# A change to a kernel

A Trainium2 kernel in raw Bass. Each change is traced through the code before it is run; then its result is given, and at the end why.

## The inputs

From the reference program:

~~~python
kernel_name = 'mk_prb_d1_jaxref_r4_3e92ba'
~~~

The reference program's inputs, by name, type and shape:

~~~text
L0_attn_u: float32 [16, 1024, 256]
L0_attn_in_proj_w: float32 [1156, 256]
L0_attn_conv_w: float32 [640, 4]
L0_attn_conv_b: float32 [640]
L0_attn_dt_bias: float32 [4]
L0_attn_A_log: float32 [4]
L0_attn_D: float32 [4]
L0_attn_x_norm_w: float32 [256]
L0_attn_x_norm_b: float32 [256]
L0_attn_rms_w: float32 [512]
L0_attn_out_proj_w: float32 [256, 512]
L0_ffn_w_gate: float32 [704, 256]
L0_ffn_w_up: float32 [704, 256]
L0_ffn_w_down: float32 [256, 704]
~~~

## The kernel

This version passes the check below. Parts that the changes do not touch are left out, as marked.

~~~python
from contextlib import ExitStack
import concourse.bass as bass
from concourse import mybir
F32 = mybir.dt.float32
U32 = mybir.dt.uint32
ALU = mybir.AluOpType
ACT = mybir.ActivationFunctionType
AX = mybir.AxisListType
P = 128
TILES = 4
BLOCK = P * TILES
HALVES = 2
TAPS = 4
# ... lines 14 to 19 left out
class Place:
    def __init__(self, seq, off):
        self.seq, self.off = seq, off
    def count(self, per, extra):
        return self.seq * (HALVES * per) + (self.off * per + extra)
    def plus(self, n):
        return Place(self.seq, self.off + n)
class Signal:
    def __init__(self, sem, per, unit=1):
        self.sem, self.per, self.unit = sem, per, unit
        self.credit = per * unit
    def at(self, place, n=None):
        n = self.per - 1 if n is None else n
        return self.sem, place.count(self.per * self.unit, (self.per + n + 1) * self.unit)
class Banks:
    def __init__(self, filled, setup, jobs):
        self.filled_sem = filled
        self.slot, self.per = {}, [0] * len(filled)
        self.order = [[name for name, b in jobs if b == bank] for bank in range(len(filled))]
        self.read_by = {}
# ... lines 40 to 53 stand in the diff
        b, i = self.slot[name]
        return self.filled_sem[b], place.count(self.per[b], self.before[b] + i + 1)
    def emptied(self, place, *name):
        b, i = self.slot[name]
        signal, ahead, n = self.read_by[self.order[b][i - 1]]
        return signal.at(place.plus(ahead - (i == 0)), n)
    def setup_filled(self, n):
        b, i = self.setup[n]
        return self.filled_sem[b], i + 1
def build(nc, u, in_proj_w, conv_w, conv_b, dt_bias, A_log, D_skip, x_norm_w, x_norm_b, rms_w,
          out_proj_w, w_gate, w_up, w_down, out):
    SEQS, LEN, DIM = u.shape
    INNER = out_proj_w.shape[1]
    HEADS = A_log.shape[0]
    FF = w_gate.shape[0]
    CONV = conv_w.shape[0]
    STATE = (CONV - INNER) // 2
    KT = DIM // P
    ZT = INNER // P
    XT = CONV // P
    assert LEN == HALVES * BLOCK and INNER == HEADS * P and HEADS == ZT and 2 * STATE == P
    MT = ZT + XT + 1
# ... lines 76 to 83 left out
    with ExitStack() as ctx:
# ... lines 85 to 94 left out
        after = sb("after", [P, P])
# ... lines 96 to 103 left out
        d_bc = sb("d_bc", [P, HEADS])
# ... lines 105 to 123 left out
        u2n = sb("u2n", [P, TILES, DIM])
# ... lines 125 to 128 left out
        u2t = sb("u2t", [P, KT, BLOCK])
        xqt = sb("xqt", [P, KT, BLOCK])
        dtr = sb("dtr", [P, TILES * HEADS])
        dtn = sb("dtn", [P, TILES * HEADS])
        dte = sb("dte", [P, TILES * HEADS])
        dtw = sb("dtw", [P, TILES * HEADS])
        dtl = sb("dtl", [P, TILES * HEADS])
# ... lines 136 to 142 left out
        zs = arena[:, 3 * part:3 * part + ZT * BLOCK].rearrange("p (m i) -> p m i", m=ZT)
        xraw = sb("xraw", [P, HALVES, XT, TAPS - 1 + BLOCK])
        xc = sb("xc", [P, XT, BLOCK])
        ct = sb("ct", [STATE, BLOCK])
        xd = sb("xd", [P, ZT, BLOCK])
# ... lines 148 to 152 left out
        state = sb("state", [STATE, 2, HEADS, P])
        kept = sb("kept", [STATE, HEADS, P])
        g = sb("g", [P, 2, HEADS, P])
        gsq = sb("gsq", [P, 2, HEADS, P])
# ... lines 157 to 159 left out
        hv = sb("hv", [P, 2, FF])
        he = sb("he", [P, 2, FF])
        hs = sb("hs", [P, 2, HB])
        hrs = sb("hrs", [P, 2, HB])
# ... lines 164 to 197 stand in the diff
        a_down = a_up + FT * DIM
        a_end = a_down + 2 * FF
        raw_in = arena[:, a_in:a_out].rearrange("p (m d) -> p m d", m=MT)
        raw_out = arena[:, a_out:a_gate].rearrange("p (m d) -> p m d", m=2)
# ... lines 202 to 206 left out
        assert a_end <= 4 * part and max(a_end - a_gate, MT * DIM) <= HALVES * XT * (TAPS - 1 + BLOCK)
        moves = []
        for k in range(KT):
            for m0 in range(0, MT, 4):
                ms = range(m0, min(m0 + 4, MT))
                n = (min(m0 * P + 4 * P, DT0 + HEADS)) - m0 * P
                moves.append(([raw_in[:, m, k * P:(k + 1) * P] for m in ms], n, P,
                              win_t[:, k, m0 * P:m0 * P + n]))
            for raw, c0 in ((raw_gate, 0), (raw_up, FF)):
                for m0 in range(0, FT, 4):
                    ms = range(m0, min(m0 + 4, FT))
                    n = min(m0 * P + 4 * P, FF) - m0 * P
                    moves.append(([raw[:, m, k * P:(k + 1) * P] for m in ms], n, P,
                                  wgu_t[:, k, c0 + m0 * P:c0 + m0 * P + n]))
        for k0 in range(0, ZT, 2):
# ... lines 222 to 227 left out
        bank = Banks([sem(f"bank{b}_filled") for b in range(8)],
                     [n % 8 for n in range(len(moves) + 1)], jobs)
        def signal(name, per, unit=1):
            return Signal(sem(name), per, unit)
# ... lines 232 to 250 left out
        u2n_done = signal("u2n_done", 1)
# ... lines 252 to 259 left out
        minus_abs_done = signal("minus_abs_done", 1)
        one_plus_done = signal("one_plus_done", 1)
# ... lines 262 to 264 left out
        tap_done = signal("tap_done", XT * (TAPS - 1))
# ... lines 266 to 279 left out
        yd_done = signal("yd_done", TILES)
        g_done = signal("g_done", TILES)
        state_done = signal("state_done", TILES)
        xc_round = signal("xc_round", 1)
        u2t_done = signal("u2t_done", KT)
        xqt_done = signal("xqt_done", KT)
        dte_done = signal("dte_done", 1)
        dtl_done = signal("dtl_done", 1)
# ... lines 288 to 292 left out
        xc_done = signal("xc_done", XT)
        xd_done = signal("xd_done", ZT)
# ... lines 295 to 297 left out
        gsq_done = signal("gsq_done", TILES)
# ... lines 299 to 301 left out
        xq_done = signal("xq_done", 1)
# ... lines 303 to 311 left out
        bank.read_by = {("dt",): (dtr_done, 0, 0)}
# ... lines 313 to 336 left out
        def _(sp):
            for s in (loaded, stored, c_moved):
                sp.sem_inc(s.sem, s.credit)
# ... lines 340 to 349 left out
            def body(at, h, more):
                if more:
                    nxt = at.plus(1)
                    sp.wait_ge(*out_done.at(at.plus(-1)))
                    sp.sem_inc(waited, 1)
                    src = u_rows[at.seq, 1] if h == 0 else u_rows[at.seq + 1, 0]
                    sp.dma_start(u_in[:, (h + 1) % 2], src).then_inc(loaded.sem, 16)
                sp.wait_ge(*xc_done.at(at, 0))
                sp.sem_inc(waited, 1)
                sp.wait_ge(*ce_done.at(at.plus(-1)))
                sp.sem_inc(waited, 1)
                sp.wait_ge(*bank.filled(at.plus(-1), "score", TILES - 1))
                sp.dma_start(ct[:, :], xc[STATE:P, XT - 1, :]).then_inc(c_moved.sem, 16)
                sp.wait_ge(*out_done.at(at))
                sp.sem_inc(waited, 1)
                sp.dma_start(out_rows[at.seq, h], o_sb[:, h]).then_inc(stored.sem, 16)
            blocks(sp, body)
            sp.wait_ge(*stored.at(Place(SEQS - 1, 1)))
# ... lines 368 to 374 stand in the diff
                b, i = bank.setup[n]
                if n >= 8:
                    pe.wait_ge(moved[n % 2], (n - 8) // 2 + 1)
                for q, src in enumerate(srcs):
                    mm = nc.tensor.transpose(banks[b][0:rows, q * P:(q + 1) * P], src, ident[:, :])
                mm.then_inc(bank.filled_sem[b], 1)
            b, i = bank.setup[len(moves)]
# ... lines 382 to 384 left out
            nc.tensor.matmul(banks[b][:, 0:HEADS], ones[0:HEADS, :], diag4[:, :], start=True, stop=True).then_inc(bank.filled_sem[b], 1)
            pe.wait_ge(moved[0], (len(moves) + 1) // 2 + 1)
            def turn(at, name, source, ready):
                for k in range(KT):
                    pe.wait_ge(*ready.at(at))
                    pe.wait_ge(*bank.emptied(at.plus(-1), "next", name, k))
                    for t in range(TILES):
                        mm = nc.tensor.transpose(banks[bank.of("next", name, k)][:, t * P:(t + 1) * P],
                                                 source[:, t, k * P:(k + 1) * P], ident[:, :])
                    mm.then_inc(bank.filled_sem[bank.of("next", name, k)], 1)
            def in_proj(at, name, col, m):
                b = bank.of(name, m)
                pe.wait_ge(*bank.emptied(at, name, m))
                for k in range(KT):
                    mm = nc.tensor.matmul(banks[b][:, :], win_t[:, k, col:col + P], u2t[:, k, :],
                                          start=(k == 0), stop=(k == KT - 1))
                mm.then_inc(bank.filled_sem[b], 1)
            def ffn_up(at, t):
                for j in range(2):
                    for name, c0 in (("gate", j * FH), ("up", FF + j * FH)):
                        b = bank.of(name, t, j)
                        pe.wait_ge(*bank.emptied(at, name, t, j))
                        for k in range(KT):
                            mm = nc.tensor.matmul(banks[b][:, 0:FH], xqt[:, k, t * P:(t + 1) * P],
                                                  wgu_t[:, k, c0:c0 + FH], start=(k == 0), stop=(k == KT - 1))
                        mm.then_inc(bank.filled_sem[b], 1)
# ... lines 411 to 416 stand in the diff
                for t in range(TILES):
                    for k in range(KT):
                        mm = nc.tensor.matmul(banks[bank.of("dt")][:, t * HEADS:(t + 1) * HEADS],
                                              u2t[:, k, t * P:(t + 1) * P], win_t[:, k, DT0:DT0 + HEADS],
                                              start=(k == 0), stop=(k == KT - 1))
# ... lines 422 to 429 stand in the diff
                    b = bank.of("seg", t)
                    pe.wait_ge(*bank.emptied(at, "seg", t))
                    nc.tensor.matmul(banks[b][:, :], after[:, :], rows, start=True, stop=True).then_inc(bank.filled_sem[b], 1)
# ... lines 433 to 438 stand in the diff
                    cols = slice(t * P, (t + 1) * P)
                    b = bank.of("xtok", t)
                    pe.wait_ge(*xc_done.at(at))
                    pe.wait_ge(*bank.emptied(at, "xtok", t))
                    for m in range(ZT):
                        mm = nc.tensor.transpose(banks[b][:, m * P:(m + 1) * P], xc[:, m, cols], ident[:, :])
                    mm.then_inc(bank.filled_sem[b], 1)
                    b = bank.of("score", t)
                    pe.wait_ge(*c_moved.at(at))
                    pe.wait_ge(*bank.emptied(at, "score", t))
                    nc.tensor.transpose(banks[b][:, 0:P], xc[:, XT - 1, cols], ident[:, :])
                    nc.tensor.matmul(banks[b][:, P:2 * P], xc[0:STATE, XT - 1, cols], ct[:, cols],
                                     start=True, stop=True).then_inc(bank.filled_sem[b], 1)
                def scan_out(t):
# ... lines 453 to 466 left out
                    mm.then_inc(bank.filled_sem[b], 1)
                    b = bank.of("state", t)
                    pe.wait_ge(*bw_done.at(at, t))
                    pe.wait_ge(*bank.emptied(at, "state", t))
# ... lines 471 to 473 left out
                    mm.then_inc(bank.filled_sem[b], 1)
                def h_turn(t):
                    pe.wait_ge(*hq_done.at(at, t))
                    for part_, ks in ((0, range(0, 4)), (1, range(4, FT))):
                        b = bank.of("ht", t, part_)
                        pe.wait_ge(*bank.emptied(at, "ht", t, part_))
                        for q, k in enumerate(ks):
                            w = P if k < FT - 1 else FR
                            mm = nc.tensor.transpose(banks[b][0:w, q * P:(q + 1) * P],
                                                     hv[:, t % 2, k * P:k * P + w], ident[:, :])
                        mm.then_inc(bank.filled_sem[b], 1)
                def output(t):
                    b = bank.of("sumsq", t)
                    pe.wait_ge(*gsq_done.at(at, t))
                    pe.wait_ge(*bank.emptied(at, "sumsq", t))
                    for m in range(ZT):
                        mm = nc.tensor.matmul(banks[b][:, 0:1], gsq[:, t % 2, m], ones[:, 0:1],
                                              start=(m == 0), stop=(m == ZT - 1))
                    mm.then_inc(bank.filled_sem[b], 1)
                    b = bank.of("out", t)
                    pe.wait_ge(*bank.emptied(at, "out", t))
                    for m in range(ZT):
                        nc.tensor.matmul(banks[b][:, 0:DIM], g[:, t % 2, m], wout_t[:, m, :],
                                         start=(m == 0), stop=(m == ZT - 1))
                    pe.wait_ge(*ht_done.at(at, 2 * t + 1))
                    for k in range(FT):
                        w = P if k < FT - 1 else FR
# ... lines 501 to 518 stand in the diff
        def _(act):
            for s in (xc_round, u2t_done, xqt_done, dte_done, dtl_done, xraw_done, tap3_done, decay_done, carry_done, zs_done,
                      xc_done, xd_done, sg_done, hc_done, ht_done, gsq_done):
                act.sem_inc(s.sem, s.credit)
            for dst, src in ((xw_bc, x_norm_w), (xb_bc, x_norm_b), (rw_bc, rms_w), (d_bc, D_skip), (a_bc, A_log)):
# ... lines 524 to 529 left out
            act.activation(a_bc[:, :], a_bc[:, :], ACT.Exp).then_inc(a_exp, 1)
            for n, (srcs, width, rows, dst) in enumerate(moves):
                if n % 2:
                    act.wait_ge(*bank.setup_filled(n))
                    act.activation(dst, banks[bank.setup[n][0]][0:rows, 0:width], ACT.Copy).then_inc(moved[1], 1)
            def turned(at, name, dst, done, guard):
                for k in range(KT):
                    b = bank.of("next", name, k)
                    act.wait_ge(*bank.filled(at.plus(-1), "next", name, k))
                    if guard is not None:
                        act.wait_ge(*guard)
                    act.activation(dst[:, k, :], banks[b][:, :], ACT.Copy).then_inc(done.sem, 1)
            def x_round(at):
                act.wait_ge(*xe_done.at(at))
                act.activation(xe[:, :], xe[:, :], ACT.Relu, bias=round_bias[:, 0:1], scale=ROUND).then_inc(xc_round.sem, 1)
            def gates(at, t):
                for j in range(2):
                    b = bank.of("gate", t, j)
                    act.wait_ge(*bank.filled(at, "gate", t, j))
                    act.wait_ge(*(h_done.at(at, 2 * t - 2 + j) if t else h_done.at(at.plus(-1), 2 * TILES - 2 + j)))
                    act.activation(sg[:, j * FH:(j + 1) * FH], banks[b][:, 0:FH], ACT.Silu).then_inc(sg_done.sem, 1)
            act.wait_ge(consts_done, 4)
            x_round(start)
            turned(start, "u", u2t, u2t_done, None)
            turned(start, "q", xqt, xqt_done, None)
            def h_round(at, t):
# ... lines 556 to 565 stand in the diff
                    act.activation(xraw[:, 1, :, 0:TAPS - 1], xraw[:, 0, :, BLOCK:], ACT.Copy).then_inc(halo_done, 1)
                for n, m in enumerate(x_order):
                    b = bank.of("x", m)
                    act.wait_ge(*bank.filled(at, "x", m))
                    if n == 0:
                        act.wait_ge(*tap_done.at(at.plus(-1)))
                        act.wait_ge(*bank.filled(at.plus(-1), "score", TILES - 1))
                        act.wait_ge(*c_moved.at(at.plus(-1)))
                        act.wait_ge(*xd_done.at(at.plus(-1)))
                    act.activation(xraw[:, h, m, TAPS - 1:], banks[b][:, :], ACT.Identity,
# ... lines 576 to 581 stand in the diff
                    if t == 0:
                        act.wait_ge(*att_done.at(at.plus(-1)))
                        act.wait_ge(*bw_done.at(at.plus(-1)))
                        act.wait_ge(*ce_done.at(at.plus(-1)))
                        act.wait_ge(*kept_done.at(at.plus(-1)))
                    act.activation(decay[:, t].rearrange("p h i -> p (h i)"), banks[b][:, :], ACT.Exp).then_inc(decay_done.sem, 1)
# ... lines 588 to 614 stand in the diff
                        if t < 2:
                            act.wait_ge(*bank.filled(at.plus(-1), "out", TILES - 2 + t))
                        else:
                            act.wait_ge(*bank.filled(at, "out", t - 2))
                        c0 = (k0 - 4 * part_) * P
                        ins = act.activation(ht[0:rows, t % 2, k0:k1].rearrange("p k i -> p (k i)"),
                                             banks[b][0:rows, c0:c0 + (k1 - k0) * P], ACT.Copy)
                        if k1 != FT - 1:
# ... lines 623 to 638 stand in the diff
            for s in (rstd1_done, rstd2_done, xv_done, xq_done, da_done, da_upto_done, att_done, ce_done,
                      kept_done, hq_done, hv_done, rg_done):
                pool.sem_inc(s.sem, s.credit)
            pool.memset(raw_in[:, MT - 1], 0.0)
# ... lines 643 to 660 left out
            def roots(at):
                pool.wait_ge(*mv_done.at(at))
                pool.tensor_tensor(rstd1[:, :], ve[:, :], minus_half[:, 0:TILES], ALU.pow).then_inc(rstd1_done.sem, 1)
                pool.wait_ge(*var2_done.at(at))
                pool.tensor_tensor(rstd2[:, :], ve2[:, :], minus_half[:, 0:TILES], ALU.pow).then_inc(rstd2_done.sem, 1)
            def spread(x, n):
                return x.unsqueeze(2).broadcast_to((P, n, FP4))
            def x_over_scale(at):
                pool.wait_ge(*xscale_done.at(at))
                pool.wait_ge(*bank.filled(at.plus(-2), "next", "q", KT - 1))
                pool.tensor_tensor(xv[:, :].rearrange("p (b e) -> p b e", e=FP4),
                                   xn[:, :, :].rearrange("p t (b e) -> p (t b) e", e=FP4),
                                   spread(xrs[:, :], TILES * WB), ALU.mult).then_inc(xv_done.sem, 1)
            def x_times_scale(at):
                pool.wait_ge(*xround_done.at(at))
                v = xv[:, :].rearrange("p (b e) -> p b e", e=FP4)
                pool.tensor_tensor(v, v, spread(xs[:, :], TILES * WB), ALU.mult).then_inc(xq_done.sem, 1)
# ... lines 678 to 687 left out
            def h_times_scale(at, t):
                pool.wait_ge(*hround_done.at(at, t))
                v = hv[:, t % 2].rearrange("p (b e) -> p b e", e=FP4)
                pool.tensor_tensor(v, v, spread(hs[:, t % 2], HB), ALU.mult).then_inc(hq_done.sem, 1)
            def rms_root(at, t):
                pool.wait_ge(*rq_done.at(at, t))
                pool.tensor_tensor(rg[:, t % 2:t % 2 + 1], rq[:, t % 2:t % 2 + 1], minus_half[:, 0:1],
                                   ALU.pow).then_inc(rg_done.sem, 1)
            def body(at, h, more):
# ... lines 697 to 699 left out
                pool.wait_ge(*da_done.at(at))
                for t in range(TILES):
                    if t == 0:
# ... lines 703 to 709 stand in the diff
                    if t < 2:
                        pool.wait_ge(*bank.filled(at.plus(-1), "state", TILES - 2 + t))
                    else:
                        pool.wait_ge(*bank.filled(at, "state", t - 2))
                    pool.tensor_tensor(att[:, t % 2], decay[:, t], scm[:, t % 2].unsqueeze(1).broadcast_to((P, HEADS, P)),
                                       ALU.mult).then_inc(att_done.sem, 1)
                    pool.wait_ge(*carry_done.at(at, t))
                    pool.wait_ge(*c_moved.at(at))
# ... lines 718 to 723 stand in the diff
                                           carry[:, t, :, P - 1:P].broadcast_to((STATE, HEADS, P)),
# ... lines 725 to 743 stand in the diff
        def _(dve):
            for s in (stats_done, mv_done, var2_done, rstd12_done, xn_done, u2n_done, xamax_done, xs_done, xrs_done,
                      xscale_done, xe_done, xt_done, xround_done, dtr_done, minus_abs_done, one_plus_done, lost_done, dt_rest_done, dt_done, tap_done, h_done, hamax_done, hs_done, hrs_done,
                      hscale_done, he_done, htm_done, hround_done, xdt_done, scm_done, bw_done, rq_done, mix_done,
                      out_done, yd_done, g_done, state_done):
                dve.sem_inc(s.sem, s.credit)
# ... lines 750 to 774 left out
            dve.sem_inc(raw_ready, 1)
# ... lines 776 to 785 left out
            dve.sem_inc(raw_ready, 1)
            link(dve.tensor_tensor(raw_out, raw_out, nsq[:, MT:MT + 2].unsqueeze(2).broadcast_to((P, 2, INNER)), ALU.mult))
            link(dve.tensor_tensor(raw_out, raw_out, rw_bc[:, :].unsqueeze(1).broadcast_to((P, 2, INNER)), ALU.mult))
            dve.sem_inc(raw_ready, 1)
# ... lines 790 to 796 left out
            dve.sem_inc(raw_ready, 1)
            dve.wait_ge(a_exp, 1)
            link(dve.tensor_scalar(a_bc[:, :], a_bc[:, :], -1.0, None, ALU.mult))
            for n, (srcs, width, rows, dst) in enumerate(moves):
                if n % 2 == 0:
                    dve.wait_ge(*bank.setup_filled(n))
                    dve.tensor_copy(dst, banks[bank.setup[n][0]][0:rows, 0:width]).then_inc(moved[0], 1)
# ... lines 804 to 806 left out
            def norm_stats(at, h):
                dve.wait_ge(*loaded.at(at))
                for t in range(TILES):
                    dve.bn_stats(stats[:, t], u_in[:, h, t]).then_inc(stats_done.sem, 1)
                dve.wait_ge(*stats_done.at(at))
                dve.sem_inc(waited, 1)
                for t in range(TILES):
                    mm = dve.bn_aggr(mv[:, t], stats[:, t])
                mm.then_inc(rstd12_done.sem, 1)
                dve.wait_ge(*rstd12_done.at(at, 0))
                dve.tensor_scalar(ve[:, :], mv[:, :, 1], EPS, None, ALU.add).then_inc(mv_done.sem, 1)
            def norm_second(at):
                dve.wait_ge(*rstd1_done.at(at))
                dve.tensor_tensor(ve2[:, :], mv[:, :, 1], rstd1[:, :], ALU.mult).then_inc(xt_done.sem, 1)
                dve.wait_ge(*xt_done.at(at, 0))
                dve.tensor_tensor(ve2[:, :], ve2[:, :], rstd1[:, :], ALU.mult).then_inc(xt_done.sem, 1)
                dve.wait_ge(*xt_done.at(at, 1))
                dve.tensor_scalar(ve2[:, :], ve2[:, :], EPS, None, ALU.add).then_inc(var2_done.sem, 1)
            def norm_apply(at, h):
                dve.wait_ge(*xv_done.at(at.plus(-1)))
                for t in range(TILES):
                    ins = dve.tensor_scalar(xn[:, t], u_in[:, h, t], mv[:, t, 0:1], rstd1[:, t:t + 1], ALU.subtract, ALU.mult)
                ins.then_inc(xn_done.sem, 1)
                dve.wait_ge(*rstd2_done.at(at))
                dve.wait_ge(*xn_done.at(at))
                for t in range(TILES):
                    if t == 0 and h is not None:
                        pass
                    ins = dve.tensor_scalar(u2n[:, t], xn[:, t], rstd2[:, t:t + 1], None, ALU.mult)
                ins.then_inc(u2n_done.sem, 1)
            def x_scales(at):
                dve.tensor_reduce(xs[:, :], xn[:, :, :].rearrange("p t (b e) -> p (t b) e", e=FP4), AX.X, ALU.max,
                                  apply_absolute_value=True).then_inc(xamax_done.sem, 1)
                dve.wait_ge(*xamax_done.at(at))
                dve.tensor_scalar(xs[:, :], xs[:, :], SIXTH, 1e-12, ALU.mult, ALU.max).then_inc(xs_done.sem, 1)
                dve.wait_ge(*xs_done.at(at))
                dve.reciprocal(xrs[:, :], xs[:, :]).then_inc(xrs_done.sem, 1)
                dve.wait_ge(*xrs_done.at(at))
                dve.tensor_scalar(xrs[:, :], xrs[:, :], JUST_BELOW, None, ALU.mult).then_inc(xscale_done.sem, 1)
            def x_exponent(at):
                dve.wait_ge(*xv_done.at(at))
                dve.tensor_scalar(xe[:, :].bitcast(U32), xv[:, :].bitcast(U32), EXPONENT, None,
                                  ALU.bitwise_and).then_inc(xe_done.sem, 1)
# ... lines 850 to 862 left out
            def h_make(at, t):
                for j in range(2):
                    b = bank.of("up", t, j)
                    dve.wait_ge(*bank.filled(at, "up", t, j))
                    dve.wait_ge(*sg_done.at(at, 2 * t + j))
                    if j == 0:
                        if t < 2:
                            dve.wait_ge(*bank.filled(at.plus(-1), "ht", TILES - 2 + t, 1))
                        else:
                            dve.wait_ge(*bank.filled(at, "ht", t - 2, 1))
# ... lines 873 to 883 left out
            def h_exponent(at, t):
                dve.wait_ge(*hv_done.at(at, t))
                dve.tensor_scalar(he[:, t % 2].bitcast(U32), hv[:, t % 2].bitcast(U32), EXPONENT, None,
                                  ALU.bitwise_and).then_inc(he_done.sem, 1)
            def h_to_grid(at, t):
                dve.wait_ge(*hc_done.at(at, t))
                dve.scalar_tensor_tensor(out=hv[:, t % 2], in0=he[:, t % 2], scalar=ROUND, in1=hv[:, t % 2], op0=ALU.add,
                                         op1=ALU.add).then_inc(htm_done.sem, 1)
                dve.wait_ge(*htm_done.at(at, t))
                dve.scalar_tensor_tensor(out=hv[:, t % 2], in0=he[:, t % 2], scalar=ROUND, in1=hv[:, t % 2], op0=ALU.add,
                                         op1=ALU.subtract, reverse1=True).then_inc(hround_done.sem, 1)
            def body(at, h, more):
                nxt = at.plus(1)
                dve.wait_ge(*bank.filled(at, "dt"))
# ... lines 898 to 901 left out
                dve.scalar_tensor_tensor(out=dtn[:, :], in0=dtr[:, :], scalar=-1.0, in1=dtr[:, :], op0=ALU.mult,
                                         op1=ALU.min).then_inc(minus_abs_done.sem, 1)
                dve.wait_ge(*dte_done.at(at))
                dve.tensor_scalar(dtw[:, :], dte[:, :], 1.0, None, ALU.add).then_inc(one_plus_done.sem, 1)
                dve.wait_ge(*one_plus_done.at(at))
                dve.scalar_tensor_tensor(out=dtn[:, :], in0=dtw[:, :], scalar=-1.0, in1=dte[:, :], op0=ALU.add,
                                         op1=ALU.subtract).then_inc(lost_done.sem, 1)
                dve.wait_ge(*lost_done.at(at))
                dve.scalar_tensor_tensor(out=dtr[:, :], in0=dtr[:, :], scalar=0.0, in1=dtn[:, :], op0=ALU.max,
                                         op1=ALU.subtract).then_inc(dt_rest_done.sem, 1)
                dve.wait_ge(*dt_rest_done.at(at))
                dve.wait_ge(*dtl_done.at(at))
                dve.wait_ge(*da_done.at(at.plus(-1)))
                dve.tensor_tensor(dts[:, :, :].rearrange("p t h -> p (t h)"), dtr[:, :], dtl[:, :], ALU.add).then_inc(dt_done.sem, 1)
                if h:
                    dve.wait_ge(halo_done, at.seq + 1)
                for n, m in enumerate(x_order):
                    dve.wait_ge(*xraw_done.at(at, n))
                    dve.wait_ge(*tap3_done.at(at, n))
                    for j in range(TAPS - 1):
# ... lines 922 to 930 stand in the diff
                        dve.wait_ge(*bank.filled(at.plus(-1), "state", TILES - 2 + t))
                    else:
                        dve.wait_ge(*bank.filled(at, "state", t - 2))
                    dve.tensor_tensor(xdt[:, t % 2], banks[b][:, :].rearrange("p (h i) -> p h i", h=HEADS),
                                      dts[:, t].unsqueeze(2).broadcast_to((P, HEADS, P)), ALU.mult).then_inc(xdt_done.sem, 1)
                    b2 = bank.of("score", t)
                    dve.wait_ge(*bank.filled(at, "score", t))
                    dve.tensor_tensor(scm[:, t % 2], banks[b2][:, P:2 * P], upto[:, :], ALU.mult).then_inc(scm_done.sem, 1)
# ... lines 939 to 963 stand in the diff
                    dve.wait_ge(*zs_done.at(at))
                    if t < 2:
                        dve.wait_ge(*bank.filled(at.plus(-1), "out", TILES - 2 + t))
                        dve.wait_ge(*gsq_done.at(at.plus(-1), TILES - 2 + t))
                    else:
                        dve.wait_ge(*bank.filled(at, "out", t - 2))
                        dve.wait_ge(*gsq_done.at(at, t - 2))
                    dve.tensor_tensor(g[:, t % 2], banks[b][:, :].rearrange("p (h i) -> p h i", h=HEADS),
# ... lines 972 to 977 stand in the diff
                    dve.wait_ge(*kept_done.at(at, t))
                    if h == 0 and t == 0:
# ... lines 980 to 985 stand in the diff
                b = bank.of("sumsq", t)
                dve.wait_ge(*bank.filled(at, "sumsq", t))
                dve.tensor_scalar(rq[:, t % 2:t % 2 + 1], banks[b][:, 0:1], 1.0 / INNER, EPS, ALU.mult,
                                  ALU.add).then_inc(rq_done.sem, 1)
            def output(at, h, t):
                b = bank.of("out", t)
                dve.wait_ge(*bank.filled(at, "out", t))
                dve.wait_ge(*rg_done.at(at, t))
                if t == 0:
                    dve.wait_ge(*stored.at(at.plus(-1)))
                dve.scalar_tensor_tensor(out=o_sb[:, h, t], in0=banks[b][:, 0:DIM], scalar=rg[:, t % 2:t % 2 + 1],
                                         in1=u_in[:, h, t], op0=ALU.mult, op1=ALU.add).then_inc(mix_done.sem, 1)
                dve.wait_ge(*mix_done.at(at, t))
                dve.tensor_tensor(o_sb[:, h, t], o_sb[:, h, t], banks[b][:, DIM:2 * DIM], ALU.add).then_inc(out_done.sem, 1)
# ... lines 1000 to 1002 left out
def kernel(**inputs):
# ... lines 1004 to 1009 left out
    for name in _NAMES:
        a = _np.ascontiguousarray(inputs[name])
        arrays[f"in_{name}"] = a
        args.append(nc.dram_tensor(f"in_{name}", a.shape, _mybir.dt.from_np(a.dtype), kind="ExternalInput").ap())
    shape = inputs["L0_attn_u"].shape
    args.append(nc.dram_tensor("out_0", shape, _mybir.dt.from_np(_np.dtype("float32")), kind="ExternalOutput").ap())
# ... lines 1016 to 1018 left out
~~~

## The check

Each version is built for the chip and then run in the instruction-level simulator with its race detector on. The run must end, and the outputs must be finite and agree with the reference within bounds. A version can fail by a data race, a semaphore race, a deadlock, NaN or inf, wrong values, a read of memory that it has not written, or a refusal by the build. The simulator fills memory that was never written with NaN and refuses most reads of bytes that still belong to an earlier tile.

## Change 1, to the kernel above

~~~diff
--- before.py
+++ after.py
@@ -40,14 +40,17 @@
         for name, bank in jobs:
             self.slot[name] = (bank, self.per[bank])
             self.per[bank] += 1
-        ahead = [name for name, _ in jobs if name[0] == "next"]
-        self.before = list(self.per)
+        self.lead, self.rest = list(self.per), [0] * len(filled)
+        for name, b in jobs:
+            if name[0] == "next":
+                self.lead[b] = self.slot[name][1]
+                self.rest[b] = self.per[b] - self.lead[b] - 1
+        ran = [0] * len(filled)
         self.setup = []
-        for bank in setup:
-            self.setup.append((bank, self.before[bank]))
-            self.before[bank] += 1
-        for name in ahead:
-            self.before[self.slot[name][0]] += 1
+        for b in setup:
+            self.setup.append((b, self.lead[b] + ran[b]))
+            ran[b] += 1
+        self.before = [per + n for per, n in zip(self.per, ran)]
     def of(self, *name):
         return self.slot[name][0]
     def filled(self, place, *name):
@@ -164,34 +167,46 @@
         ht = sb("ht", [P, 2, FT, P])
         o_sb = sb("o_sb", [P, 2, TILES, DIM])
         banks = [ctx.enter_context(nc.psum_tensor(f"bank{b}", [P, 512], F32)) for b in range(8)]
-        jobs, wide = [], [0]
-        def w_job(*name):
-            jobs.append((name, wide[0] % 2))
-            wide[0] += 1
-        w_job("dt")
+        jobs = []
+        def job(*name):
+            jobs.append((name, len(jobs) % 8))
+        def ffn_jobs(t):
+            for j in range(2):
+                job("gate", t, j)
+                job("up", t, j)
+        job("dt")
         x_order = [XT - 1] + list(range(ZT))
         for m in x_order:
-            w_job("x", m)
+            job("x", m)
         for t in range(TILES):
-            w_job("seg", t)
-            w_job("cum", t)
+            job("seg", t)
+            job("cum", t)
+        ffn_jobs(0)
         for m in range(ZT):
-            w_job("z", m)
-        for k in range(KT):
-            w_job("next", "u", k)
-        for k in range(KT):
-            w_job("next", "q", k)
+            job("z", m)
+        job("xtok", 0)
+        job("score", 0)
         for t in range(TILES):
-            for j in range(2):
-                jobs.append((("gate", t, j), 2 + 2 * j))
-                jobs.append((("up", t, j), 3 + 2 * j))
-        for t in range(TILES + 1):
-            if t < TILES:
-                jobs += [(("xtok", t), 6), (("score", t), 7)]
+            if t < TILES - 1:
+                ffn_jobs(t + 1)
+            if t == TILES - 2:
+                for k in range(KT):
+                    job("next", "u", k)
+            if t == TILES - 1:
+                for k in range(KT):
+                    job("next", "q", k)
+            job("ht", t, 0)
+            job("ht", t, 1)
+            if t < TILES - 1:
+                job("xtok", t + 1)
+                job("score", t + 1)
+            job("y", t)
+            job("state", t)
             if t:
-                jobs += [(("sumsq", t - 1), 6), (("out", t - 1), 7)]
-            if t < TILES:
-                jobs += [(("ht", t, 0), 6), (("ht", t, 1), 7), (("y", t), 6), (("state", t), 7)]
+                job("sumsq", t - 1)
+                job("out", t - 1)
+        job("sumsq", TILES - 1)
+        job("out", TILES - 1)
         a_in, a_out = 0, MT * DIM
         a_gate = a_out + 2 * INNER
         a_up = a_gate + FT * DIM
@@ -368,7 +383,7 @@
         @blk.tensor
         def _(pe):
             for b in range(8):
-                pe.sem_inc(bank.filled_sem[b], bank.per[b])
+                pe.sem_inc(bank.filled_sem[b], bank.lead[b])
             pe.wait_ge(consts_done, 4)
             pe.wait_ge(raw_ready, 3)
             for n, (srcs, width, rows, dst) in enumerate(moves):
@@ -411,6 +426,11 @@
             xv3 = xv[:, :].rearrange("p (t d) -> p t d", t=TILES)
             turn(start, "u", u2n, u2n_done)
             turn(start, "q", xv3, xq_done)
+            pe.wait_ge(*u2t_done.at(start))
+            pe.wait_ge(*xqt_done.at(start))
+            for b in range(8):
+                if bank.rest[b]:
+                    pe.sem_inc(bank.filled_sem[b], bank.rest[b])
             def body(at, h, more):
                 pe.wait_ge(*u2t_done.at(at))
                 pe.wait_ge(*bank.emptied(at, "dt"))
@@ -422,8 +442,6 @@
                 mm.then_inc(bank.filled_sem[bank.of("dt")], 1)
                 for m in x_order:
                     in_proj(at, "x", (ZT + m) * P, m)
-                pe.wait_ge(*xqt_done.at(at))
-                ffn_up(at, 0)
                 for t in range(TILES):
                     pe.wait_ge(*da_upto_done.at(at, t))
                     rows = da_upto[:, t].rearrange("p h i -> p (h i)")
@@ -433,6 +451,8 @@
                     b = bank.of("cum", t)
                     pe.wait_ge(*bank.emptied(at, "cum", t))
                     nc.tensor.matmul(banks[b][0:STATE, :], ones[:, 0:STATE], rows, start=True, stop=True).then_inc(bank.filled_sem[b], 1)
+                pe.wait_ge(*xqt_done.at(at))
+                ffn_up(at, 0)
                 for m in range(ZT):
                     in_proj(at, "z", m * P, m)
                 def scan_in(t):
@@ -501,18 +521,20 @@
                         mm = nc.tensor.matmul(banks[b][:, DIM:2 * DIM], ht[0:w, t % 2, k, :], wdown_t[0:w, k, :],
                                               start=(k == 0), stop=(k == FT - 1))
                     mm.then_inc(bank.filled_sem[b], 1)
-                for t in range(TILES):
-                    scan_in(t)
+                scan_in(0)
+                for t in range(TILES):
                     if t < TILES - 1:
                         ffn_up(at, t + 1)
+                    if t == TILES - 2 and more:
+                        turn(at.plus(1), "u", u2n, u2n_done)
+                    if t == TILES - 1 and more:
+                        turn(at.plus(1), "q", xv3, xq_done)
+                    h_turn(t)
+                    if t < TILES - 1:
+                        scan_in(t + 1)
+                    scan_out(t)
                     if t:
                         output(t - 1)
-                    h_turn(t)
-                    scan_out(t)
-                    if t == 2 and more:
-                        turn(at.plus(1), "u", u2n, u2n_done)
-                if more:
-                    turn(at.plus(1), "q", xv3, xq_done)
                 output(TILES - 1)
             blocks(pe, body)
         @blk.scalar
@@ -556,10 +578,6 @@
                 act.wait_ge(*he_done.at(at, t))
                 act.activation(he[:, t % 2], he[:, t % 2], ACT.Relu, bias=round_bias[:, 0:1], scale=ROUND).then_inc(hc_done.sem, 1)
             def body(at, h, more):
-                act.wait_ge(*minus_abs_done.at(at))
-                act.activation(dte[:, :], dtn[:, :], ACT.Exp).then_inc(dte_done.sem, 1)
-                act.wait_ge(*one_plus_done.at(at))
-                act.activation(dtl[:, :], dtw[:, :], ACT.Ln).then_inc(dtl_done.sem, 1)
                 if h:
                     act.wait_ge(*xraw_done.at(at.plus(-1)))
                     act.wait_ge(*tap_done.at(at.plus(-1)))
@@ -576,6 +594,12 @@
                                    bias=bias[:, ZT + m:ZT + m + 1]).then_inc(xraw_done.sem, 1)
                     act.activation(xc[:, m, :], banks[b][:, :], ACT.Identity, bias=bias_tap[:, m:m + 1],
                                    scale=cw[:, m, TAPS - 1:TAPS]).then_inc(tap3_done.sem, 1)
+                    if n == 0:
+                        act.wait_ge(*minus_abs_done.at(at))
+                        act.activation(dte[:, :], dtn[:, :], ACT.Exp).then_inc(dte_done.sem, 1)
+                    if n == 1:
+                        act.wait_ge(*one_plus_done.at(at))
+                        act.activation(dtl[:, :], dtw[:, :], ACT.Ln).then_inc(dtl_done.sem, 1)
                 for t in range(TILES):
                     b = bank.of("seg", t)
                     act.wait_ge(*bank.filled(at, "seg", t))
@@ -588,27 +612,39 @@
                     b = bank.of("cum", t)
                     act.wait_ge(*bank.filled(at, "cum", t))
                     act.activation(carry[:, t].rearrange("p h i -> p (h i)"), banks[b][0:STATE, :], ACT.Exp).then_inc(carry_done.sem, 1)
+                for n, m in enumerate(x_order):
+                    act.wait_ge(*tap_done.at(at, (TAPS - 1) * (n + 1) - 1))
+                    act.activation(xc[:, m, :], xc[:, m, :], ACT.Silu).then_inc(xc_done.sem, 1)
+                gates(at, 0)
+                for m in range(ZT):
+                    if m == 0:
+                        act.wait_ge(*yd_done.at(at.plus(-1)))
+                    act.wait_ge(*xc_done.at(at, m + 1))
+                    act.activation(xd[:, m, :], xc[:, m, :], ACT.Copy, scale=d_bc[:, m:m + 1]).then_inc(xd_done.sem, 1)
                 for m in range(ZT):
                     b = bank.of("z", m)
                     act.wait_ge(*bank.filled(at, "z", m))
                     if m == 0:
                         act.wait_ge(*g_done.at(at.plus(-1)))
                     act.activation(zs[:, m, :], banks[b][:, :], ACT.Silu, bias=bias[:, m:m + 1]).then_inc(zs_done.sem, 1)
-                gates(at, 0)
-                for n, m in enumerate(x_order):
-                    act.wait_ge(*tap_done.at(at, (TAPS - 1) * (n + 1) - 1))
-                    act.activation(xc[:, m, :], xc[:, m, :], ACT.Silu).then_inc(xc_done.sem, 1)
-                for m in range(ZT):
-                    if m == 0:
-                        act.wait_ge(*yd_done.at(at.plus(-1)))
-                    act.wait_ge(*xc_done.at(at, m + 1))
-                    act.activation(xd[:, m, :], xc[:, m, :], ACT.Copy, scale=d_bc[:, m:m + 1]).then_inc(xd_done.sem, 1)
-                h_round(at, 0)
+                    if m == 1:
+                        h_round(at, 0)
+                def square(t):
+                    act.wait_ge(*g_done.at(at, t))
+                    if t < 2:
+                        act.wait_ge(*bank.filled(at.plus(-1), "sumsq", TILES - 2 + t))
+                    else:
+                        act.wait_ge(*bank.filled(at, "sumsq", t - 2))
+                    act.activation(gsq[:, t % 2], g[:, t % 2], ACT.Square).then_inc(gsq_done.sem, 1)
                 for t in range(TILES):
                     if t < TILES - 1:
                         gates(at, t + 1)
-                    if t == 1 and more:
+                    if t == 0 and more:
                         x_round(at.plus(1))
+                    if t == TILES - 2 and more:
+                        turned(at.plus(1), "u", u2t, u2t_done, bank.filled(at, "z", ZT - 1))
+                    if t == TILES - 1 and more:
+                        turned(at.plus(1), "q", xqt, xqt_done, bank.filled(at, "up", TILES - 1, 1))
                     for part_, k0, k1, rows in ((0, 0, 4, P), (1, 4, FT - 1, P), (1, FT - 1, FT, FR)):
                         b = bank.of("ht", t, part_)
                         act.wait_ge(*bank.filled(at, "ht", t, part_))
@@ -623,16 +659,7 @@
                             ins.then_inc(ht_done.sem, 1)
                     if t < TILES - 1:
                         h_round(at, t + 1)
-                    act.wait_ge(*g_done.at(at, t))
-                    if t < 2:
-                        act.wait_ge(*bank.filled(at.plus(-1), "sumsq", TILES - 2 + t))
-                    else:
-                        act.wait_ge(*bank.filled(at, "sumsq", t - 2))
-                    act.activation(gsq[:, t % 2], g[:, t % 2], ACT.Square).then_inc(gsq_done.sem, 1)
-                    if t == 2 and more:
-                        turned(at.plus(1), "u", u2t, u2t_done, bank.filled(at, "z", ZT - 1))
-                if more:
-                    turned(at.plus(1), "q", xqt, xqt_done, bank.filled(at, "up", TILES - 1, 1))
+                    square(t)
             blocks(act, body)
         @blk.gpsimd
         def _(pool):
@@ -703,7 +730,12 @@
                         pool.wait_ge(*bank.filled(at.plus(-1), "cum", TILES - 1))
                     pool.tensor_tensor(da_upto[:, t], upto[:, :].unsqueeze(1).broadcast_to((P, HEADS, P)),
                                        da[:, t].unsqueeze(2).broadcast_to((P, HEADS, P)), ALU.mult).then_inc(da_upto_done.sem, 1)
+                if more:
+                    roots(at.plus(1))
                 h_over_scale(at, 0)
+                if more:
+                    x_over_scale(at.plus(1))
+                h_times_scale(at, 0)
                 for t in range(TILES):
                     pool.wait_ge(*scm_done.at(at, t))
                     pool.wait_ge(*decay_done.at(at, t))
@@ -718,6 +750,8 @@
                     pool.tensor_tensor(ce[:, t % 2], carry[:, t],
                                        ct[:, t * P:(t + 1) * P].unsqueeze(1).broadcast_to((STATE, HEADS, P)),
                                        ALU.mult).then_inc(ce_done.sem, 1)
+                    if t:
+                        h_times_scale(at, t)
                     if h or t:
                         pool.wait_ge(*state_done.at(*((at, t - 1) if t else (at.plus(-1), TILES - 1))))
                         pool.tensor_tensor(kept[:, :, :], state[:, t % 2],
@@ -725,19 +759,13 @@
                                            ALU.mult).then_inc(kept_done.sem, 1)
                     else:
                         pool.sem_inc(kept_done.sem, 1)
-                    h_times_scale(at, t)
                     if t < TILES - 1:
                         h_over_scale(at, t + 1)
-                    if t:
-                        rms_root(at, t - 1)
-                    if more and t == 0:
-                        roots(at.plus(1))
-                    if more and t == 1:
-                        pass
-                    if more and t == 0:
-                        x_over_scale(at.plus(1))
-                    if more and t == 2:
+                    if t == 1 and more:
                         x_times_scale(at.plus(1))
+                    if t > 1:
+                        rms_root(at, t - 2)
+                rms_root(at, TILES - 2)
                 rms_root(at, TILES - 1)
             blocks(pool, body)
         @blk.vector
@@ -922,9 +950,18 @@
                         dve.scalar_tensor_tensor(out=xc[:, m, :], in0=xraw[:, h, m, j:j + BLOCK], scalar=cw[:, m, j:j + 1],
                                                  in1=xc[:, m, :], op0=ALU.mult, op1=ALU.add).then_inc(tap_done.sem, 1)
                         dve.wait_ge(*tap_done.at(at, (TAPS - 1) * n + j))
+                if more:
+                    norm_stats(nxt, (h + 1) % 2)
+                    norm_second(nxt)
+                    dve.wait_ge(*bank.filled(at.plus(-1), "next", "u", KT - 1))
+                    norm_apply(nxt, (h + 1) % 2)
+                    x_scales(nxt)
                 h_make(at, 0)
                 h_exponent(at, 0)
-                for t in range(TILES):
+                if more:
+                    x_exponent(nxt)
+                h_to_grid(at, 0)
+                def scan_operands(t):
                     b = bank.of("xtok", t)
                     dve.wait_ge(*bank.filled(at, "xtok", t))
                     if t < 2:
@@ -939,25 +976,14 @@
                     dve.wait_ge(*decay_done.at(at, t))
                     dve.tensor_tensor(bw[:, t % 2], banks[b2][:, 0:STATE].unsqueeze(1).broadcast_to((P, HEADS, STATE)),
                                       decay[:, t, :, P - 1:P].broadcast_to((P, HEADS, STATE)), ALU.mult).then_inc(bw_done.sem, 1)
-                    h_to_grid(at, t)
+                scan_operands(0)
+                for t in range(TILES):
                     if t < TILES - 1:
                         h_make(at, t + 1)
-                    if t:
-                        self_rms(dve, at, t - 1)
-                    if more and t == 0:
-                        norm_stats(nxt, (h + 1) % 2)
-                        norm_second(nxt)
-                        dve.wait_ge(*bank.filled(at.plus(-1), "next", "u", KT - 1))
-                        norm_apply(nxt, (h + 1) % 2)
-                        x_scales(nxt)
-                    if more and t == 1:
-                        x_exponent(nxt)
-                    if more and t == 2:
+                        h_exponent(at, t + 1)
+                        scan_operands(t + 1)
+                    if t == 0 and more:
                         x_to_grid(nxt)
-                    if t < TILES - 1:
-                        h_exponent(at, t + 1)
-                    if t:
-                        output(at, h, t - 1)
                     b = bank.of("y", t)
                     dve.wait_ge(*bank.filled(at, "y", t))
                     dve.wait_ge(*xd_done.at(at))
@@ -972,6 +998,8 @@
                                       xd[:, :, t * P:(t + 1) * P], ALU.add).then_inc(yd_done.sem, 1)
                     dve.wait_ge(*yd_done.at(at, t))
                     dve.tensor_tensor(g[:, t % 2], g[:, t % 2], zs[:, :, t * P:(t + 1) * P], ALU.mult).then_inc(g_done.sem, 1)
+                    if t < TILES - 1:
+                        h_to_grid(at, t + 1)
                     b = bank.of("state", t)
                     dve.wait_ge(*bank.filled(at, "state", t))
                     psum = banks[b][0:STATE, :].rearrange("p (h i) -> p h i", h=HEADS)
@@ -980,6 +1008,9 @@
                         dve.tensor_copy(state[:, (t + 1) % 2], psum).then_inc(state_done.sem, 1)
                     else:
                         dve.tensor_tensor(state[:, (t + 1) % 2], psum, kept[:, :, :], ALU.add).then_inc(state_done.sem, 1)
+                    if t:
+                        self_rms(dve, at, t - 1)
+                        output(at, h, t - 1)
                 self_rms(dve, at, TILES - 1)
                 output(at, h, TILES - 1)
             def self_rms(dve, at, t):
~~~

### Trace

**1. Hunks in order.**
- `Banks.__init__`: new `lead`, `rest`, `ran`; new `setup` numbering and `before`.
- Job list: two-bank, two-pair and 6/7 placement becomes round robin, `len(jobs) % 8`.
- PE prologue: increments by `bank.lead[b]`; after `turn(start, ...)` come two waits, then increments by `bank.rest[b]`.
- PE body: `ffn_up(at, 0)` moves after seg/cum; the "q" `turn` moves inside the tile loop; order of `h_turn`, `scan_in`, `scan_out`, `output` altered.
- ACT body: Exp/Ln of dt, `xc` Silu, `gates(0)`, `xd`, `h_round(0)`, `square` and `turned` reordered.
- Pool body: `roots`, `x_over_scale`, `h_times_scale`, `x_times_scale`, `rms_root` moved.
- DVE body: next-block norm work hoisted; `scan_operands` extracted and run one tile ahead; `h_to_grid`, `self_rms`, `output` moved.

**2. Job numbers.** `banks[b][:, :]` viewed with h=HEADS and P columns gives HEADS = ZT = 4, so XT = 5. `banks[b][:, DIM:2 * DIM]` in 512 columns allows KT of at most 2; take KT = 2.
- dt 0; x 1–5; seg/cum 6–13; gate/up(0) 14–17; z 18–21; xtok/score(0) 22, 23.
- t=0: ffn(1) 24–27, ht 28, 29, xtok/score(1) 30, 31, y/state 32, 33.
- t=1: ffn(2) 34–37, ht 38, 39, xtok/score(2) 40, 41, y/state 42, 43, sumsq/out(0) 44, 45.
- t=2: ffn(3) 46–49, next u 50, 51, ht 52, 53, xtok/score(3) 54, 55, y/state 56, 57, sumsq/out(1) 58, 59.
- t=3: next q 60, 61, ht 62, 63, y/state 64, 65, sumsq/out(2) 66, 67, sumsq/out(3) 68, 69.

There are 70 jobs: banks 0–5 hold 9, banks 6 and 7 hold 8. The PE body issues in this same order when `more` holds.

**3. Does the first round's counting close?** Next u sits on banks 2 and 3 at index 6, so lead is 6 and rest 2. Next q sits on banks 4 and 5 at index 7: lead 7, rest 1. Other banks have rest 0. With s setup fills on bank 2, the semaphore goes 6, then 6+s, then 7+s after `turn(start, "u", ...)`, then 9+s after the rest. `filled(start-1, "next", "u", 0)` asks for -9 + (9+s) + 6 + 1 = 7+s, which matches. The first fill of the body makes 10+s, and `filled` at index 0 asks for 9+s+1. `setup_filled` asks for lead+ran+1, also right.

**4. Can the rest increment overtake a transpose's increment?** A sequencer increment does not wait for an engine instruction to complete. Here `pe.wait_ge(*u2t_done.at(start))` and the `xqt_done` wait stand before it; ACT raises those only after meeting the `filled` waits of `turned`. The order holds.

**5. Do early trips deadlock from the reorder?**
- PE `xtok(0)`, bank 6, needs gate(0,0) read. ACT runs `gates(at, 0)` right after the `xc` Silus, which need only DVE taps.
- `score(0)`, bank 7, needs up(0,0) read by `h_make(at, 0)`. DVE reaches that after `norm_second`, which needs Pool's `roots`; those now precede `h_over_scale(at, 0)`, so no cycle appears.
- `x_exponent(nxt)` needs `xv_done`; Pool runs `h_over_scale(at, 0)` first, fed by `h_make(at, 0)`, already issued.
- ACT `h_round(at, 0)` after z 1 needs `h_exponent(at, 0)`, issued earlier by DVE. PE's z jobs do not depend on it beyond bank reads.
- Middle trip, t=1: DVE `scan_operands(2)` precedes y(1), and PE `scan_in(2)` precedes `scan_out(1)`. Its wait on state(0) concerns an earlier fill.

These close. Pool's `h_times_scale(at, t)` before `kept` needs `h_to_grid(t)`, which DVE issues after g(t-1) and before state(t-1); `kept(t)` then gets its `state_done(t-1)`.

**6. What happens in the last block, where `more` is false?** SP's `u_rows[at.seq + 1, 0]` under `if more` would name a nonexistent sequence in the last block, so `more` must be false there. PE has `if t == TILES - 2 and more: turn(...)` and the same guard for q; neither has an else. Jobs 50, 51, 60 and 61 are then never issued. In the old list, next jobs were the last on banks 0 and 1, so skipping them shifted nothing. Now bank 2 carries sumsq(1) (58) and sumsq(2) (66) after job 50; bank 3 carries out(1) and out(2); bank 4 sumsq(3); bank 5 out(3).

**7. Follow sumsq(1) at t=2 of the last block.** PE calls `output(1)` and waits `bank.emptied(at, "sumsq", 1)`. Its predecessor is `order[2][6]` = ("next","u",0). The `read_by` entry is in lines left out, so its exact lag is not shown. ACT's `turned(at.plus(1), ...)` raises `u2t_done` for the next block; that call is also guarded by `more`, so a signal for that block does not come.

**8. Does the finding rest on the unseen entry?** Suppose that wait passes. DVE's `bank.filled(at, "sumsq", 1)` asks, relative to the block's base on bank 2, for index 7 plus one = 8. Bank 2 has received jobs 0–5 of its list (6) and then sumsq(1): 7. The next increment is sumsq(2), in `output(2)` at t=3. The final sumsq(2) on that bank asks for 9 and the semaphore can reach at most 8. DVE's `self_rms(dve, at, 2)` never passes. Bank 5 likewise ends one short for out(3). No printed line adds the missing increments; `rest` is given only once, in the prologue.

**9. Does KT = 1 escape?** Next u is then 50 on bank 2 with 58 after it; next q is 59 on bank 3, and out(3), 67, follows it there. The shortage remains.

**10. Weighing.** First-block counting and the engine reorder close on the printed lines. The last block omits fills that later jobs on the same banks count, on every schedule. The forecast is a hang in the last block, with PE stuck before sumsq(1) or DVE stuck at a `filled` wait.

Verdict before the run: it deadlocks (chance of passing: 6 in 100).

### Result

The version deadlocked.

~~~text
DeadlockException: Deadlock detected!
simulate(): machine quiescent with 11 timeline(s) still parked — deadlock:
  Core 0: DVE waits for PL, PL waits for DVE.
  The program has branches, so an instruction said to be still to come may never run.
  Core 0: DVE is stuck at I-3550 (RegisterAlu, just before kernel.py:1027): rg_done (Sem188) is 4 and must be >= 5. PL I-2783 (TensorTensor, kernel.py:721) would add 1, but comes 1 instruction after I-2781, where PL is stuck; 15 more instructions would add to it.
  Core 0: PL is stuck at I-2781 (TensorTensor, kernel.py:714): hscale_done (Sem147) is 7 and must be >= 8. DVE I-3417 (TensorScalarPtr, kernel.py:911) adds 1 on each pass of its loop, and DVE is stuck in that loop at I-3550; 15 more instructions would add to it.
  Core 0: PE is stuck at I-563 (Matmult, kernel.py:502): out_done (Sem156) is 4 and must be >= 5. DVE I-3554 (TensorTensor, kernel.py:1030) would add 1, but comes 2 instructions after I-3550, where DVE is stuck; 15 more instructions would add to it.
  Core 0: SP is stuck at I-100 (EventSemaphore, just before kernel.py:380): out_done (Sem156) is 4 and must be >= 8. DVE I
~~~

## Trying a fix

`rg_done` starts at its credit 4, so DVE's >= 5 is `output(at, h, 0)` in the first block, at its tile 1. Pool waits `hscale_done` >= 8, `h_over_scale(at, 3)` at its tile 2; the change's `rms_root(at, t - 2)` follows that call. Tile 3's scale needs `h_make(at, 3)`, DVE's tile 2: a cycle. PE's and SP's `out_done` waits follow; SP's culprit is cut. Pool must run root t-1 in tile t; DVE's order then stands. The trace missed this. Its steps 6 to 8 hold as a second fault: the last block omits `next` fills counted by banks 2 to 5, and likely the reader signals before `sumsq(1)`, `out(1)`, `sumsq(3)`, `out(3)`. PE and ACT must supply both, PE after each bank's predecessor is emptied.

~~~diff
--- before.py
+++ after.py
@@ -530,4 +530,9 @@
                     if t == TILES - 1 and more:
                         turn(at.plus(1), "q", xv3, xq_done)
+                    if t >= TILES - 2 and not more:
+                        name = "u" if t == TILES - 2 else "q"
+                        for k in range(KT):
+                            pe.wait_ge(*bank.emptied(at, "next", name, k))
+                            pe.sem_inc(bank.filled_sem[bank.of("next", name, k)], 1)
                     h_turn(t)
                     if t < TILES - 1:
@@ -646,4 +651,9 @@
                     if t == TILES - 1 and more:
                         turned(at.plus(1), "q", xqt, xqt_done, bank.filled(at, "up", TILES - 1, 1))
+                    if t >= TILES - 2 and not more:
+                        name, done = ("u", u2t_done) if t == TILES - 2 else ("q", xqt_done)
+                        for k in range(KT):
+                            act.wait_ge(*bank.filled(at, "next", name, k))
+                            act.sem_inc(done.sem, 1)
                     for part_, k0, k1, rows in ((0, 0, 4, P), (1, 4, FT - 1, P), (1, FT - 1, FT, FR)):
                         b = bank.of("ht", t, part_)
@@ -764,7 +774,6 @@
                     if t == 1 and more:
                         x_times_scale(at.plus(1))
-                    if t > 1:
-                        rms_root(at, t - 2)
-                rms_root(at, TILES - 2)
+                    if t:
+                        rms_root(at, t - 1)
                 rms_root(at, TILES - 1)
             blocks(pool, body)
~~~

Root t-1 now needs only DVE's and PE's work of tile t, which Pool has already fed, so the cycle opens. In the last block the stand-in increments follow waits that order them behind the previous fill of each bank, so counts stay exact. The risks are the unseen `read_by` entries for `next` jobs, and a buffer race from the reorder in left-out lines. Both look modest, and the printed waits cover most buffers. Chance of passing: 77 in 100.

The patched version passed the check.

The pass bears out the Pool cycle; nothing was run on a chip. The last-block fill was never run alone, and its reader signals rest on left-out `read_by` lines. "Pool must run root t-1 in tile t" is too strong: DVE could take `output` after the next tile's `h_exponent`. Root t-1 does not need "only DVE's and PE's work": ACT's `square(t - 1)` feeds its sumsq. Both faults are cured; Pool's two-tile lag is given up.

## Why change 1 failed

Each engine runs its stream in order, so a blocked wait holds back everything behind it: a wait's supplier may not stand behind a wait on the waiting engine's later work. The starting kernel also had `h_over_scale(at, t + 1)` ahead of `rms_root(at, t - 1)`, and DVE issues `h_make(at, t + 1)` before `output(at, h, t - 1)` in both versions. The change put `rms_root(at, t - 2)` in that place on Pool, and DVE runs `output(at, h, t - 2)` before that `h_make`. A chip would hang too: the Trainium skill names unsatisfiable semaphore waits a cause of hangs.

The trace in hindsight. The outcome was reached by a wrong cause: steps 6 to 8 decided it with skipped "next" fills in the last block, but the run stopped in the first.

Step 5, "These close", is false: it weighs neither DVE's `rg_done` wait in `output` nor the place of `rms_root` in Pool's stream. Step 10, "the engine reorder close on the printed lines" and "a hang in the last block", fail likewise.

The last-block shortage was never reached by a failing run, but the printed counts make it real if, as step 6 argues, `more` is false there. The patched version supplies those fills and passes, which does not test that hunk alone. KT = 2 was a guess, for which step 9 tries the alternative; step 7 meets an unprinted `read_by` entry, which step 8 argues around; `blocks` is left out.

To carry over. When a reorder runs one engine's tile work ahead or behind, write the instruction order of every engine that the waits link, over as many trips as the lag spans. Then check that each wait's supplier does not sit behind a wait that needs, directly or through another engine, later work of the waiting engine.
